# A change to a kernel

A Trainium2 kernel in Tile. Each change is traced through the code before it is run; then its result is given, and at the end why.

## The inputs

The reference program's inputs, by name, type and shape:

~~~text
x: float32 [12500, 256]
src: int32 [200000]
dst: int32 [200000]
L0_gnn_W_pre: float32 [256, 256]
L0_gnn_b_pre: float32 [256]
L0_gnn_W1: float32 [256, 256]
L0_gnn_b1: float32 [256]
L0_gnn_W2: float32 [256, 256]
L0_gnn_b2: float32 [256]
L0_gnn_W_post: float32 [256, 256]
L0_gnn_b_post: float32 [256]
L1_gnn_weight: float32 [256, 256]
L1_gnn_attn_l: float32 [4, 64]
L1_gnn_attn_r: float32 [4, 64]
~~~

## The kernel

This version passes the check below. Parts that the changes do not touch are left out, as marked.

~~~python
from contextlib import ExitStack
import concourse.bass as bass
import concourse.tile as tile
from concourse import mybir
from concourse._compat import with_exitstack
from concourse.masks import make_identity
F32 = mybir.dt.float32
BF16 = mybir.dt.bfloat16
I32 = mybir.dt.int32
AF = mybir.ActivationFunctionType
ALU = mybir.AluOpType
AX = mybir.AxisListType
PSUM = bass.MemoryType.PSUM
DRAM = bass.MemoryType.DRAM
P = 128
# ... lines 16 to 36 left out
):
    nc = tc.nc
    N, D = x.shape
    (E,) = src.shape
    H, C = attn_l.shape
    KC = D // P
    WT = 2
    WN = WT * P
    NW = -(-N // WN)
    NT = NW * WT
    ET = -(-E // P)
    EG = -(-ET // P)
    U = -(-E // (NW * P)) + 2
    assert EG * P >= ET + U and N <= E and D == H * C
    DA = D + 2 * H
    const = ctx.enter_context(tc.tile_pool(name="const", bufs=1))
    work = ctx.enter_context(tc.tile_pool(name="work", bufs=2))
    psum = ctx.enter_context(tc.tile_pool(name="psum", bufs=2, space=PSUM))
    dram = ctx.enter_context(tc.tile_pool(name="dram", bufs=1, space=DRAM))
# ... lines 56 to 71 left out
    rows = const.tile([P, NT, D], F32, name="rows")
# ... lines 73 to 80 left out
    with tc.tile_pool(name="prep", bufs=1) as prep:
# ... lines 82 to 136 left out
        ends = prep.tile([P, EG, NW], F32, name="ends")
        nc.vector.scalar_tensor_tensor(ends, number, 1.0, may, op0=ALU.add, op1=ALU.mult)
# ... lines 139 to 154 left out
    with tc.tile_pool(name="deg", bufs=1) as deg:
# ... lines 156 to 167 left out
        count = psum.tile([P, NT], F32, name="po")
        B = 16
        for t0 in range(0, ET, B):
            n = min(B, ET - t0)
            hot_p = deg.tile([P, B, P], BF16, name="hot_p", bufs=2)
            hot_t = deg.tile([P, B, NT], BF16, name="hot_t", bufs=2)
# ... lines 174 to 180 left out
        root = deg.tile([P, NT], F32, name="root")
        nc.scalar.activation(root, count, AF.Sqrt, bias=1.0)
        nc.vector.reciprocal(dinv, root)
    def load_x(w, name):
        t = work.tile([P, WT, D], F32, name=name, bufs=3)
        n0, n1 = w * WN, min((w + 1) * WN, N)
# ... lines 187 to 221 left out
    def to_table(ht, w_sb, w, table):
        for c in range(WT):
            po = psum.tile([P, D], F32, name="po")
            times(ht, w_sb, c, po)
            t = w * WT + c
            nc.vector.tensor_scalar(rows[:, t, :], po, dinv[:, t:t + 1], None, op0=ALU.mult)
        nc.gpsimd.dma_start(table[w * WN:(w + 1) * WN, :].rearrange("(c p) d -> p c d", p=P),
                            rows[:, w * WT:(w + 1) * WT, :])
    def add_edges(table):
        with tc.tile_pool(name="edges", bufs=2) as ep:
            for w in range(NW):
# ... lines 233 to 237 left out
                with tc.For_i(first, end, U) as t:
                    to = ep.tile([P, U], F32, name="to")
                    nc.vector.tensor_scalar(to, dst_t[:, bass.ds(t, U)], float(-w * WN), None,
                                            op0=ALU.add)
                    frm = ep.tile([P, U], I32, name="frm")
                    nc.vector.tensor_copy(frm, src_t[:, bass.ds(t, U)])
                    acc = [psum.tile([P, D], F32, name=f"acc{c}", bufs=1) for c in range(WT)]
                    for j in range(U):
                        got = ep.tile([P, D], F32, name="got", bufs=16)
                        nc.gpsimd.indirect_dma_start(
                            out=got, out_offset=None, in_=table[:],
                            in_offset=bass.IndirectOffsetOnAxis(ap=frm[:, j:j + 1], axis=0))
                        hot = ep.tile([P, WN], F32, name="hot", bufs=4)
                        nc.vector.tensor_scalar(hot, iota_n, to[:, j:j + 1], None,
                                                op0=ALU.is_equal)
# ... lines 253 to 255 left out
                    for c in range(WT):
                        r = rows[:, w * WT + c, :]
                        nc.vector.tensor_add(r, r, acc[c])
    def received(w, bias):
        h = work.tile([P, WT, D], F32, name="h")
        for c in range(WT):
            t = w * WT + c
            nc.vector.scalar_tensor_tensor(h[:, c, :], rows[:, t, :], dinv[:, t:t + 1], bias,
                                           op0=ALU.mult, op1=ALU.add)
        return h
    for w in range(NW):
# ... lines 267 to 273 left out
        for m in range(KC):
            nc.scalar.activation(h1[:, m, :], pm[:, m, :], AF.Identity, bias=bp[:, m:m + 1])
# ... lines 276 to 278 left out
    wo = load_w(w_post, "wo")
    b2r = load_row(b2, "b2r")
    bor = load_row(b_post, "bor")
    wg = const.tile([P, KC, DA], F32, name="wg")
    nc.scalar.dma_start(wg[:, :, :D], w_gat.rearrange("(k p) n -> p k n", p=P))
    for i, a in enumerate((attn_l, attn_r)):
        ar = load_row(a.rearrange("h c -> (h c)"), f"attn{i}")
        for k in range(KC):
            prod = work.tile([P, H, C], F32, name="prod")
            nc.vector.tensor_mul(prod.rearrange("p h c -> p (h c)"), wg[:, k, :D], ar)
            nc.vector.tensor_reduce(wg[:, k, D + i * H:D + (i + 1) * H], prod, AX.X, ALU.add)
# ... lines 290 to 293 left out
    for w in range(NW):
        xb = load_x(w, "xt")
        for c in range(WT):
            nc.gpsimd.tensor_tensor(xb[:, c, :], xb[:, c, :], bor, ALU.add)
        ht = relu_turned(received(w, b2r))
        for c in range(WT):
            po = psum.tile([P, D], F32, name="po")
            times(ht, wo, c, po)
            nc.vector.tensor_add(rows[:, w * WT + c, :], po, xb[:, c, :])
        ht = relu_turned(normed(rows[:, w * WT:(w + 1) * WT, :]))
        got = work.tile([P, WT, DA], F32, name="xa")
        for c in range(WT):
            pm = psum.tile([P, DA], F32, name="pm")
            times(ht, wg, c, pm)
            nc.scalar.activation(got[:, c, :], pm, AF.Copy)
        nc.sync.dma_start(table3[w * WN:(w + 1) * WN, :].rearrange("(c p) d -> p c d", p=P), got)
    G = 7
    left = table3[:].rearrange("n (a h) -> (n a) h", h=H)
    with tc.tile_pool(name="att", bufs=2) as ap:
        for t0 in range(0, NT, G):
            g = min(G, NT - t0)
            xa = ap.tile([P, G, DA], F32, name="xg", bufs=3)
            al = ap.tile([P, G, H], F32, name="al", bufs=3)
            for j in range(g):
                nc.gpsimd.indirect_dma_start(
                    out=xa[:, j, :], out_offset=None, in_=table3[:],
                    in_offset=bass.IndirectOffsetOnAxis(ap=dst_i[:, t0 + j:t0 + j + 1], axis=0))
                nc.gpsimd.indirect_dma_start(
                    out=al[:, j, :], out_offset=None, in_=left,
                    in_offset=bass.IndirectOffsetOnAxis(ap=al_i[:, t0 + j:t0 + j + 1], axis=0))
            s = ap.tile([P, G, H], F32, name="s")
            nc.vector.tensor_add(s[:, :g, :], al[:, :g, :], xa[:, :g, D + H:])
            nc.vector.scalar_tensor_tensor(s[:, :g, :], s[:, :g, :], SLOPE, s[:, :g, :],
                                           op0=ALU.mult, op1=ALU.max)
            m = ap.tile([P, G], F32, name="m")
            nc.vector.tensor_reduce(m[:, :g], s[:, :g, :], AX.X, ALU.max)
            nc.vector.tensor_sub(s[:, :g, :], s[:, :g, :],
                                 m[:, :g, None].to_broadcast([P, g, H]))
            nc.scalar.activation(s[:, :g, :], s[:, :g, :], AF.Exp)
            nc.vector.tensor_reduce(m[:, :g], s[:, :g, :], AX.X, ALU.add)
            nc.vector.reciprocal(m[:, :g], m[:, :g])
            nc.vector.tensor_mul(s[:, :g, :], s[:, :g, :],
                                 m[:, :g, None].to_broadcast([P, g, H]))
            res = ap.tile([P, G, D], F32, name="res", bufs=3)
            for j in range(g):
                part = ap.tile([P, H, C], F32, name="part")
                nc.vector.tensor_mul(part, xa[:, j, :D].rearrange("p (h c) -> p h c", h=H),
                                     s[:, j, :, None].to_broadcast([P, H, C]))
                mix = ap.tile([P, C], F32, name="mix")
                nc.vector.tensor_reduce(mix, part.rearrange("p h c -> p c h"), AX.X, ALU.add)
                nc.vector.tensor_add(res[:, j, :].rearrange("p (h c) -> p h c", h=H),
                                     rows[:, t0 + j, :].rearrange("p (h c) -> p h c", h=H),
                                     mix[:, None, :].to_broadcast([P, H, C]))
            n0, n1 = t0 * P, min((t0 + g) * P, N)
            k, r = divmod(n1 - n0, P)
            if k:
                nc.sync.dma_start(out[n0:n0 + k * P, :].rearrange("(c p) d -> p c d", p=P),
                                  res[:, :k, :])
            if r:
                nc.sync.dma_start(out[n0 + k * P:n1, :], res[:r, k, :])
def fast_path(
# ... lines 355 to 358 left out
    src: bass.AP,
# ... lines 360 to 365 left out
    b2: bass.AP,
    w_post: bass.AP,
    b_post: bass.AP,
# ... lines 369 to 372 left out
):
    nc = tc.nc
    N, D = x.shape
    (E,) = src.shape
    H, C = attn_l.shape
    KC = D // P
    J = 14
    CE = J * P
    NCH = -(-E // CE)
    NT = -(-N // P)
    assert D == H * C
    M = 112
    LAG = 96
    OFF = 2 * LAG + P
    BW = OFF + P
    D1 = D + 4
    DA = D + 2 * H
    DR = D + H
    G = 7
    NG = NT // G
    assert NG * G == NT
    nj = [min(J, -(-(E - c * CE) // P)) for c in range(NCH)]
    complete = [min(max((M * c - LAG) // P, 0), NT) for c in range(NCH)] + [NT]
    assert NCH <= P and complete[NCH - 1] >= NT - 2
    const = ctx.enter_context(tc.tile_pool(name="fconst", bufs=1))
    dram = ctx.enter_context(tc.tile_pool(name="fdram", bufs=1, space=DRAM))
    table1 = dram.tile([NT * P, D1], F32, name="ftable1")
    table2 = dram.tile([NT * P, D], F32, name="ftable2")
    kept_x = dram.tile([NT * P, D], F32, name="kept_x")
    AC = -(-N // CE)
    XW = (M * (AC - 1) + OFF + P - 1) // P + 1
# ... lines 404 to 409 stand in the diff
    nc.gpsimd.iota(iota_w, pattern=[[1, P]], base=0, channel_multiplier=0,
                   allow_small_or_imprecise_dtypes=True)
    eps = const.tile([P, 1], F32, name="feps")
    nc.vector.memset(eps, EPS)
    warm = const.tile([P, 1], F32, name="warm")
    nc.scalar.activation(warm, eps, AF.Sqrt)
    src_t = const.tile([P, NCH, J], I32, name="fsrc_t")
    to_t = const.tile([P, NCH, J], F32, name="to_t")
    offs = const.tile([1, NCH], I32, name="offs")
    dinv = const.tile([P, NT], F32, name="fdinv")
    dinv2 = const.tile([P, NT], F32, name="fdinv2")
    root_t = const.tile([NT, P], F32, name="root_t")
    base_b = const.tile([P, NCH], F32, name="base_b")
    row_i = const.tile([P, AC], I32, name="row_i")
    keeps = const.tile([NCH, 2], F32, name="keeps")
    counted = const.tile([1, 1], F32, name="fcounted")
    lane = const.tile([P, 1], F32, name="lane")
    nc.gpsimd.iota(lane, pattern=[[0, 1]], base=0, channel_multiplier=1,
                   allow_small_or_imprecise_dtypes=True)
    wf = const.tile([P, KC, D], F32, name="wf")
    bb = const.tile([2, D], F32, name="bb")
    with tc.tile_pool(name="fprep", bufs=1) as prep:
# ... lines 432 to 437 left out
        CP = [c_of[k + 1] - c_of[k] for k in range(NPT)]
        Q = [n // L for n in CP]
        I = J * max(Q)
        BLOCK = 4 * max(CP)
        JB = [min(BLOCK // n, J) for n in CP]
        NA = NT * P // LB
        AW = [(n * M + NL) // LB + 2 for n in CP]
        AW = [n + n % 2 for n in AW]
        assert all(n % L == 0 for n in CP) and M % LB == 0 and max(AW) <= 256
        a_of = [max(M * c - LAG, 0) // LB for c in c_of[:-1]]
        w_of = [0] + [((M * c - LAG) // P) // G * G for c in c_of[1:-1]] + [NT]
        last = E - (NCH - 1) * CE
        def load_edges(e, pad, name):
            t = prep.tile([NCH, CE], I32, name=name)
            if last < CE:
                nc.vector.memset(t[:, last:], pad)
            some = (NCH - 1) // 16 * 16
            for c0, c1 in ((0, some), (some, NCH - 1)):
                nc.sync.dma_start(t[c0:c1, :],
                                  e[c0 * CE:c1 * CE].rearrange("(c e) -> c e", e=CE))
            nc.sync.dma_start(t[NCH - 1:NCH, :last], e[None, (NCH - 1) * CE:])
# ... lines 459 to 468 left out
        def load_x(g):
            n0, n1 = g * G * P, min((g + 1) * G * P, N)
            xt = prep.tile([P, G, D1], F32, name="fxt", bufs=XB)
            nc.gpsimd.memset(xt[:, :, D:], 0.0)
            k, r = divmod(n1 - n0, P)
            if k < G:
                nc.gpsimd.memset(xt[:, k:, :], 0.0)
            nc.sync.dma_start(xt[:, :k, :D],
                              x[n0:n0 + k * P, :].rearrange("(c p) d -> p c d", p=P))
            if r:
                nc.sync.dma_start(xt[:r, k, :D], x[n0 + k * P:n1, :])
            xs.append(xt)
        XB = 11
        for g in range(XB):
            load_x(g)
            if g == 1:
                src_r = load_edges(src, 0, "fsrc_r")
# ... lines 486 to 511 left out
        low_i = prep.tile([NCH, J], I32, name="low_i")
        nc.vector.tensor_scalar(low_i, dst_r.rearrange("c (j e) -> c j e", e=P)[:, :, 0],
                                ~(LB - 1), None, op0=ALU.bitwise_and)
        low = prep.tile([NCH, J], F32, name="low")
        nc.vector.tensor_copy(low, low_i)
        near = prep.tile([NCH, CE], F32, name="near_f")
        nc.vector.tensor_tensor(near.rearrange("c (j e) -> c j e", e=P),
                                dst_r.rearrange("c (j e) -> c j e", e=P),
                                low[:, :, None].to_broadcast([NCH, J, P]), ALU.subtract)
        by_kq = prep.tile([NCH, NPT, max(Q)], F32, name="by_kq")
        nc.vector.tensor_reduce(by_kq, perm, AX.X, ALU.add)
        by_kl = prep.tile([NCH, NPT, L], F32, name="by_kl")
        nc.vector.tensor_reduce(by_kl, perm.rearrange("c k q l -> c k l q"), AX.X, ALU.add)
        low_q = [prep.tile([NCH, J, q], F32, name=f"low_q{k}") for k, q in enumerate(Q)]
        for k, q in enumerate(Q):
            nc.gpsimd.tensor_mul(low_q[k], low[:, :, None].to_broadcast([NCH, J, q]),
                                 by_kq[:, k, None, :q].to_broadcast([NCH, J, q]))
        base = prep.tile([NCH, 1], F32, name="base")
        nc.vector.tensor_copy(base, dst_r[:, 0:1])
        to_f = prep.tile([NCH, CE], F32, name="fto_f")
        nc.vector.tensor_scalar(to_f, dst_r, base, None, op0=ALU.subtract)
        near_t = prep.tile([P, J, NCH], BF16, name="near_t")
        deg = prep.tile([P, NT], F32, name="fdeg")
        root = prep.tile([P, NT], F32, name="froot")
# ... lines 536 to 542 left out
        mean_i = prep.tile([NCH, 1], I32, name="mean_i")
# ... lines 544 to 547 left out
        nc.gpsimd.tensor_scalar(off, off, float(P * NT), None, op0=ALU.min)
# ... lines 549 to 552 left out
        nc.gpsimd.tensor_scalar(keeps[:, 1:2], keeps[:, 1:2], float(NL), float(P), op0=ALU.add,
                                op1=ALU.min)
        nc.gpsimd.tensor_scalar(ok[:, 0:1], off, 0.0, None, op0=ALU.is_ge)
        nc.gpsimd.tensor_scalar(ok[:, 1:2], off, float(OFF), None, op0=ALU.is_le)
        for i in range(2):
            nc.gpsimd.tensor_mul(keeps[:, 0:1], keeps[:, 0:1], ok[:, i:i + 1])
        nc.gpsimd.tensor_scalar(off, off, 0.0, float(OFF), op0=ALU.max, op1=ALU.min)
        with tc.tile_pool(name="wpsum", bufs=2, space=PSUM) as psum:
            wpt = prep.tile([P, KC, D], F32, name="wpt")
            for k in range(KC):
# ... lines 563 to 566 left out
                nc.scalar.activation(wpt[:, k, :], pt, AF.Copy)
            for i in range(KC):
# ... lines 569 to 572 left out
                nc.scalar.activation(wf[:, i, :], pw, AF.Copy)
# ... lines 574 to 577 left out
            nc.scalar.activation(bb[:1, :], pw[:1, :], AF.Copy)
        with tc.tile_pool(name="fpsum", bufs=2, space=PSUM) as psum, \
                tc.tile_pool(name="cpsum", bufs=1, space=PSUM) as cpsum:
# ... lines 581 to 585 left out
            def turned(rows, t, copy):
                for j0 in range(0, J, 4):
                    n = min(4, J - j0)
                    pt = psum.tile([P, 4, NCH], F32, name="ft")
                    for j in range(j0, j0 + n):
                        nc.tensor.transpose(pt[:, j - j0, :], rows[:, j * P:(j + 1) * P],
                                            ident[:NCH, :NCH])
                    copy(t[:, j0:j0 + n, :], pt[:, :n, :])
            def by_act(o, i):
                nc.scalar.activation(o, i, AF.Copy)
            turned(near, near_t, by_act)
            a_bf = prep.tile([I, NPT, L], BF16, name="a_bf")
            pa = psum.tile([I, NPT, L], F32, name="ft")
            for k, q in enumerate(Q):
                nc.tensor.matmul(pa[:J * q, k, :], low_q[k].rearrange("c j q -> c (j q)"),
                                 by_kl[:, k, :], start=True, stop=True)
                nc.scalar.activation(a_bf[:J * q, k, :], pa[:J * q, k, :], AF.Copy,
                                     scale=1.0 / LB, bias=-float(a_of[k]))
            turned(to_f, to_t.rearrange("p c j -> p j c"), by_act)
            src_f = prep.tile([NCH, CE], F32, name="fsrc_f")
            def turn_src():
                nc.scalar.activation(src_f, src_r, AF.Copy)
                turned(src_f, src_t.rearrange("p c j -> p j c"), by_act)
            parts = {}
            def count_block(k, j0):
                m = min(JB[k], J - j0)
                n, q_n, rows = CP[k], Q[k], J * Q[k]
                hot = prep.tile([P, R * BLOCK], BF16, name="hot_r", bufs=2)
                hot = hot[:, :R * m * n].rearrange("p (r j c) -> p r j c", j=m, c=n)
                near = near_t[:, None, j0:j0 + m, c_of[k]:c_of[k + 1]]
                nc.vector.tensor_tensor(
                    hot, near.to_broadcast([P, R, m, n]),
                    iota_r[:, :, :m * n].rearrange("p r (j c) -> p r j c", c=n), ALU.is_equal)
                if j0 == 0:
                    parts[k] = cpsum.tile([I, R, L], F32, name="tiles", bufs=2)[:rows]
                for j in range(m):
                    for q in range(q_n):
                        i = (j0 + j) * q_n + q
                        nc.tensor.matmul(parts[k], slide[:, I - 1 - i:I - 1 - i + rows],
                                         hot[:, :, j, q * L:(q + 1) * L], start=(i == 0),
                                         stop=(i == rows - 1))
            def place(k):
                rows, aw = J * Q[k], AW[k]
                tiles = prep.tile([I, R, L], BF16, name="tiles_b", bufs=2)[:rows]
                nc.scalar.activation(tiles, parts[k], AF.Copy)
                hot = prep.tile([I, L * max(AW)], BF16, name="hot_n", bufs=2)
                hot = hot[:rows, :L * aw].rearrange("i (l a) -> i l a", a=aw)
                nc.vector.tensor_tensor(hot, a_bf[:rows, k, :, None].to_broadcast([rows, L, aw]),
                                        iota_a[:rows, :, :aw], ALU.is_equal)
# ... lines 635 to 647 left out
                for r0, a0 in ((0, w0 * BQ), (R, w0 * BQ - 1)):
                    a, end = max(a0, 0), a0 + nw * BQ
                    while a < end:
                        i, o = divmod(a, 512)
# ... lines 652 to 659 left out
            def stats(g):
# ... lines 661 to 666 left out
                nc.scalar.activation(sc[:, w0:w0 + G], mv[:, w0:w0 + G, 1], AF.Sqrt, bias=eps)
            def norms(k):
                w0, w1 = w_of[k], w_of[k + 1]
                nc.vector.tensor_scalar(deg[:, w0:w1], parts[k][:, :w1 - w0], 1.0, None,
                                        op0=ALU.add)
                nc.scalar.activation(root[:, w0:w1], deg[:, w0:w1], AF.Sqrt)
                nc.vector.reciprocal(sc[:, w0:w1], sc[:, w0:w1])
                nc.vector.reciprocal(dinv[:, w0:w1], root[:, w0:w1])
                nc.vector.tensor_mul(sc[:, w0:w1], sc[:, w0:w1], dinv[:, w0:w1])
                nc.vector.scalar_tensor_tensor(nb[:, w0:w1], mv[:, w0:w1, 0], -1.0, sc[:, w0:w1],
                                               op0=ALU.mult, op1=ALU.mult)
                to_scale.extend(range(w0 // G, w1 // G))
            to_scale = []
            def scale(both):
                g = to_scale.pop(0)
                t = xs[g]
                nc.gpsimd.tensor_copy(t[:, :, D], dinv[:, g * G:(g + 1) * G])
                for i in range(G):
                    w = g * G + i
                    h = t[:, i, :D]
                    if both and i % 2:
                        nc.vector.tensor_scalar(h, h, sc[:, w:w + 1], nb[:, w:w + 1],
                                                op0=ALU.mult, op1=ALU.add)
                        nc.vector.tensor_scalar(h, h, 0.0, None, op0=ALU.max)
                    else:
                        nc.scalar.activation(h, h, AF.Relu, bias=nb[:, w:w + 1],
# ... lines 693 to 695 left out
                if g + XB < NG:
                    load_x(g + XB)
            stats(0)
            blocks = [(k, j0) for k in range(NPT) for j0 in range(0, J, JB[k])]
            for s, (k, j0) in enumerate(blocks):
                count_block(k, j0)
                if s + 1 < NG:
                    stats(s + 1)
                if j0 + JB[k] >= J:
                    place(k)
                if k and (j0 == JB[k] or JB[k] >= J):
# ... lines 707 to 716 left out
        psum = wpsum.enter_context(tc.tile_pool(name="kpsum", bufs=1, space=PSUM))
        pk = psum.tile([1, 2, P], F32, name="ft")
        nc.tensor.transpose(pk[:, 0, :NCH], off, ident[:NCH, :NCH])
        nc.vector.tensor_copy(offs, pk[:, 0, :NCH])
        some = prep.tile([P, 1], F32, name="degs")
        nc.vector.tensor_reduce(some, deg, AX.X, ALU.add)
        nc.tensor.transpose(pk[:, 1, :], some, ident)
        nc.vector.tensor_reduce(counted, pk[:, 1, :], AX.X, ALU.add)
        nc.vector.tensor_scalar(counted, counted, float(E + NT * P), None, op0=ALU.is_equal)
        wide = prep.tile([NCH, P], F32, name="wide")
        nc.vector.tensor_copy(wide, base.to_broadcast([NCH, P]))
        pb = psum.tile([P, NCH], F32, name="fb")
        nc.tensor.matmul(pb, wide, ident[:NCH, :NCH], start=True, stop=True)
        nc.vector.tensor_copy(base_b, pb)
        nc.vector.tensor_scalar(row_i, base_b[:, :AC], lane, float(XW * P - 1), op0=ALU.add,
                                op1=ALU.min)
# ... lines 733 to 743 stand in the diff
        far = work.tile([P, 2, NCH], F32, name="far2", bufs=1)
        nc.vector.tensor_reduce(far[:, 0, :], to_t, AX.X, ALU.min)
        c, (n, r) = NCH - 1, divmod(last, P)
        nc.vector.tensor_reduce(far[:, 1, :c], to_t[:, :c, :], AX.X, ALU.max)
        nc.vector.tensor_reduce(far[:, 1, c:], to_t[:, c, None, :n], AX.X, ALU.max)
        if r:
            nc.vector.tensor_tensor(far[:r, 1, c:], far[:r, 1, c:], to_t[:r, c, n:n + 1], ALU.max)
        pt = psum.tile([P, KC + 1, P], F32, name="fpt", bufs=1)
        for i in range(2):
            nc.tensor.transpose(pt[:NCH, i, :], far[:, i, :], ident)
        ends = work.tile([NCH, 2], F32, name="far_ends", bufs=1)
        nc.vector.tensor_reduce(ends[:, 0:1], pt[:NCH, 0, :], AX.X, ALU.min)
        nc.vector.tensor_reduce(ends[:, 1:2], pt[:NCH, 1, :], AX.X, ALU.max)
        nc.vector.tensor_scalar(ends[:, 0:1], ends[:, 0:1], 0.0, None, op0=ALU.is_ge)
        nc.vector.tensor_tensor(ends[:, 1:2], ends[:, 1:2], keeps[:, 1:2], ALU.is_lt)
        nc.vector.tensor_mul(ends[:, 0:1], ends[:, 0:1], ends[:, 1:2])
        nc.vector.tensor_mul(ends[:, 0:1], ends[:, 0:1], keeps[:, 0:1])
        nc.tensor.transpose(pt[:1, 2, :NCH], ends[:, 0:1], ident[:NCH, :NCH])
        kept = work.tile([1, 1], F32, name="n_kept", bufs=1)
        nc.vector.tensor_reduce(kept, pt[:1, 2, :NCH], AX.X, ALU.add)
        nc.vector.tensor_add(kept, kept, counted)
        nc.vector.tensor_scalar(bad_row, kept, -1.0, float(NCH + 1), op0=ALU.mult, op1=ALU.add)
# ... lines 766 to 773 stand in the diff
            for k in range(KC):
                prod = work.tile([P, H, C], F32, name="fprod", bufs=1)
                nc.vector.tensor_mul(prod.rearrange("p h c -> p (h c)"), wg[:, k, :D], ar)
                nc.vector.tensor_reduce(wg[:, k, D + i * H:D + (i + 1) * H], prod, AX.X,
                                        ALU.add)
    def convolve(ep, table, stride, width, ahead, with_sum, psum, prepare, finish):
        state = {"w": 0, "n": 0}
        due, taken = [], {}
        new_rows = [max(min(P, NT * P - P * w - BW), 0) for w in range(NT)]
        def at(t, step, fills=None, then=None):
            d = {"t": t, "n": state["n"], "step": step, "fills": fills, "then": then}
            state["n"] += 1
            due.append(d)
            return d
        def do(d):
            if d in due:
                due.remove(d)
                if d["fills"]:
                    if taken.get(d["fills"]) is not None:
                        do(taken[d["fills"]])
                    taken[d["fills"]] = d["then"]
# ... lines 795 to 801 left out
        def new_buf():
            buf = work.tile([P, KC, BW], F32, name="buf", bufs=4)
            sbuf = work.tile([1, BW], F32, name="sbuf", bufs=4) if with_sum else None
            return buf, sbuf
        def load_rows(n0, n):
# ... lines 807 to 809 left out
            nc.sync.dma_start(s[:n, :], table[n0:n0 + n, :])
            return s
        def turn_sums(rows, i, v):
            for k in range(KC):
                nc.tensor.transpose(v["pt"][:, i * KC + k, :], rows[:, k * P:(k + 1) * P], ident)
            if with_sum:
                nc.tensor.transpose(v["ps"][:, i, :], rows[:, D:D + 1], ident)
        def new_turned(v):
            v["pt"] = psum.tile([P, 2 * KC, P], F32, name="fturn", bufs=1)
            if with_sum:
                v["ps"] = psum.tile([1, 2, P], F32, name="fsum", bufs=1)
        state["buf"] = new_buf()
        for n0 in range(0, BW, P):
            v, n = {}, min(P, BW - n0)
            new_turned(v)
            turn_sums(load_rows(n0, n), 0, v)
            nc.vector.tensor_copy(state["buf"][0][:, :, n0:n0 + n], v["pt"][:, :KC, :n])
            if with_sum:
                nc.vector.tensor_copy(state["buf"][1][:, n0:n0 + n], v["ps"][:, 0, :n])
        def ready(w):
            if w < NT:
# ... lines 831 to 838 stand in the diff
            nc.vector.tensor_tensor(h[:, :n, :], iota_p[:, None, :].to_broadcast([P, n, P]),
                                    to_t[:, c, :n, None].to_broadcast([P, n, P]), ALU.is_equal)
            return h
        def close(c, acc, t):
            sb = work.tile([P, width], F32, name="fsums", bufs=3)
            nc.scalar.activation(sb, acc, AF.Copy)
            v = {}
            near = c + 3 >= NCH
            def turn(_):
                new_turned(v)
                turn_sums(sb, 0, v)
                if complete[c + 1] > state["w"] and state["next"][1] is not None:
                    turn_sums(state["next"][1], 1, v)
            def add(now):
                buf, sbuf = state["buf"]
                off = nc.values_load(offs[0:1, c:c + 1], engines=(mybir.EngineType.DVE,),
                                     min_val=0, max_val=OFF,
                                     skip_runtime_bounds_check_because="clamped on the chip")
                b = buf[:, :, bass.ds(off, P)]
                nc.vector.tensor_add(b, b, v["pt"][:, :KC, :])
                if with_sum:
                    b = sbuf[:, bass.ds(off, P)]
                    nc.vector.tensor_add(b, b, v["ps"][:, 0, :])
                shift(now)
            def shift(now):
                w = state["w"]
                if w == complete[c + 1]:
# ... lines 866 to 872 stand in the diff
                    if rows is None:
                        nc.vector.memset(nxt[:, :, BW - P:], 0.0)
                    else:
                        nc.vector.tensor_copy(nxt[:, :, BW - P:], v["pt"][:, KC:, :])
                    if with_sum:
                        nc.vector.tensor_copy(nxs[:, :BW - P], sbuf[:, P:])
                        if rows is None:
                            nc.vector.memset(nxs[:, BW - P:], 0.0)
                        else:
                            nc.vector.tensor_copy(nxs[:, BW - P:], v["ps"][:, 1, :])
                    state["buf"] = nxt, nxs
                then = None
                for i, (o, step, fills) in reversed(list(enumerate(steps))):
                    then = at(now + (i + 1 if near else o), lambda _, step=step: step(), fills, then)
                state["w"] += 1
                ready(w + 1)
                if state["w"] < complete[c + 1]:
                    shift(now)
            at(t + (1 if c + 1 == NCH else 4 if near else 8), turn)
            at(t + (2 if c + 1 == NCH else 6 if near else 13), add)
        tiles = [(c, j) for c in range(NCH) for j in range(nj[c])]
        hots = {0: hot_of(0)}
        for t, (c, j) in enumerate(tiles):
            if j == 0:
                acc = psum.tile([P, width], F32, name="facc", bufs=2 if not with_sum else 3)
            if j == 0:
                gots = ep.tile([P, J, stride], F32, name="fgot", bufs=ahead)
            got = gots[:, j, :]
            nc.gpsimd.indirect_dma_start(
                out=got, out_offset=None, in_=table[:],
                in_offset=bass.IndirectOffsetOnAxis(ap=src_t[:, c, j:j + 1], axis=0))
# ... lines 904 to 911 left out
    def in_psum(psum, w, name, shape, other, other_shape, bufs=1):
        if w + 1 < NT:
            return psum.tile(shape, F32, name=name, bufs=1)
        return psum.tile(other_shape, F32, name=other, bufs=bufs)
    def fills(w, name):
        return name if w + 1 < NT else name + "_last"
    def prepare1(work, w):
        fs = work.tile([2, P], F32, name="fins", bufs=4)
        nc.sync.dma_start(fs[1:2, :], root_t[w:w + 1, :])
        return fs
    def finish1(work, psum, w, buf, sbuf, fs):
        nc.vector.tensor_copy(fs[:1, :], sbuf[:, :P])
        v = {}
        def d():
            po = v["po"] = in_psum(psum, w, "fpo", [P, D], "facc", [P, D + 1], 3)[:, :D]
            for k in range(KC):
                nc.tensor.matmul(po, buf[:, k, :P], wf[:, k, :], start=(k == 0), stop=False)
            nc.tensor.matmul(po, fs, bb, start=False, stop=True)
        def e():
            o = work.tile([P, D], F32, name="fo", bufs=3)
            nc.scalar.activation(o, v["po"], AF.Relu, scale=dinv2[:, w:w + 1])
            nc.scalar.dma_start(table2[w * P:(w + 1) * P, :], o)
            if w == 0:
                load_late(work)
                check_chunks(work, psum)
        return [(6, d, fills(w, "fpo")), (10, e, None)]
    with tc.tile_pool(name="psum1", bufs=1, space=PSUM) as psum, \
# ... lines 939 to 973 stand in the diff
                                           op0=ALU.mult, op1=ALU.add)
            nc.sync.dma_start(kept_x[w * P:(w + 1) * P, :], x2)
            st = work.tile([P, 6], F32, name="st2")
            nc.vector.bn_stats(st, x2)
            mv = v["mv"] = work.tile([P, 2], F32, name="mv2")
            nc.vector.bn_aggr(mv, st)
            v["sc"] = work.tile([P, 1], F32, name="sc2")
            nc.scalar.activation(v["sc"], mv[:, 1:2], AF.Sqrt, bias=eps)
        def h():
            nc.vector.reciprocal(v["sc"], v["sc"])
            v["nb"] = work.tile([P, 1], F32, name="nb2")
            nc.vector.scalar_tensor_tensor(v["nb"], v["mv"][:, 0:1], -1.0, v["sc"],
                                           op0=ALU.mult, op1=ALU.mult)
            v["h"] = work.tile([P, D], F32, name="h2")
            nc.scalar.activation(v["h"], v["x2"], AF.Relu, bias=v["nb"], scale=v["sc"])
        def i():
            pt = v["pt2"] = in_psum(psum, w, "fpt", [P, KC, P], "fturn", [P, 2 * KC, P])
            for k in range(KC):
                nc.tensor.transpose(pt[:, k, :], v["h"][:, k * P:(k + 1) * P], ident)
        def k():
            v["ht"] = work.tile([P, KC, P], F32, name="ht2")
# ... lines 995 to 1014 stand in the diff
        nc.sync.dma_start(to_all, dst[c * CE:(c + 1) * CE].partition_broadcast(P))
        return to_all
    def turn_hots(pool, c, to_all, bufs):
        hot_t[c] = pool.tile([P, CE], F32, name="hot_t", bufs=bufs)
        nc.vector.tensor_scalar(hot_t[c], to_all, base_b[:, c:c + 1], lane,
# ... lines 1020 to 1093 stand in the diff
                                  res[:, :k, :])
# ... lines 1095 to 1102 stand in the diff
                mix(g - 2)
def kernel_body(tc, *args):
    nc = tc.nc
    with tc.tile_pool(name="flag", bufs=1) as flag:
        bad = flag.tile([1, 1], I32, name="bad")
        with ExitStack() as ctx:
            with tc.manual_schedule():
                fast_path(ctx, tc, bad, *args)
        n_bad = nc.values_load(bad[0:1, 0:1], min_val=0, max_val=1 << 20,
                               skip_runtime_bounds_check_because="a count of chunks")
        with tc.If(n_bad > 0):
            with ExitStack() as ctx:
                general_path(ctx, tc, *args)
_INS = ['x', 'src', 'dst', 'L0_gnn_W_pre', 'L0_gnn_b_pre', 'L0_gnn_W1', 'L0_gnn_b1', 'L0_gnn_W2',
# ... lines 1117 to 1136 left out
~~~

## The check

Each version is built for the chip and then run in the instruction-level simulator with its race detector on. The run must end, and the outputs must be finite and agree with the reference within bounds. A version can fail by a data race, a semaphore race, a deadlock, NaN or inf, wrong values, a read of memory that it has not written, or a refusal by the build. The simulator fills memory that was never written with NaN and refuses most reads of bytes that still belong to an earlier tile. Tile gives a tile its slot at its first write; tiles of one tag take their slots in the order in which the code first writes them, while other ready work may be reordered; a deadlock over slots is found when the kernel is built.

## Change 1, to the kernel above

~~~diff
--- before.py
+++ after.py
@@ -404,6 +404,9 @@
     assert AC * J == NT and AC * CE <= E and XW < NT
     table_r = dram.tile([XW * P, DR], F32, name="table_r")
     table_l = dram.tile([NT * P, H], F32, name="table_l")
+    LW = 3
+    table_e = dram.tile([NT * P, H], F32, name="table_e")
+    roots = dram.tile([NT, P], F32, name="roots")
     ident = const.tile([P, P], F32, name="fident")
     make_identity(nc, ident)
     iota_w = const.tile([P, P], F32, name="iota_w")
@@ -733,11 +736,12 @@
         pr = psum.tile([NT, P], F32, name="fr")
         nc.tensor.transpose(pr, root, ident)
         nc.vector.tensor_copy(root_t, pr)
+        nc.sync.dma_start(roots, root_t)
         wpsum.close()
     wb = const.tile([P, KC, D], F32, name="fwb")
     wo = const.tile([P, KC, D], F32, name="fwo")
-    b2r = const.tile([1, D], F32, name="fb2r")
-    bor = const.tile([1, D], F32, name="fbor")
+    b2c = const.tile([P, KC], F32, name="fb2c")
+    bob = const.tile([P, D], F32, name="fbob")
     wg = const.tile([P, KC, DA], F32, name="fwg")
     def check_chunks(work, psum):
         last = E - (NCH - 1) * CE
@@ -766,8 +770,8 @@
     def load_late(work):
         for t, w in ((wb, w2), (wo, w_post), (wg[:, :, :D], w_gat)):
             nc.scalar.dma_start(t, w.rearrange("(k p) n -> p k n", p=P))
-        nc.scalar.dma_start(b2r, b2[None, :])
-        nc.scalar.dma_start(bor, b_post[None, :])
+        nc.scalar.dma_start(b2c, b2.rearrange("(k p) -> p k", p=P))
+        nc.scalar.dma_start(bob, b_post.partition_broadcast(P))
         for i, a in enumerate((attn_r, attn_l)):
             ar = work.tile([P, D], F32, name="far", bufs=1)
             nc.scalar.dma_start(ar, a.rearrange("h c -> (h c)").partition_broadcast(P))
@@ -831,8 +835,12 @@
                 n = new_rows[w]
                 state["next"] = prepare(w), load_rows(P * w + BW, n) if n else None
         ready(0)
-        iota_p = psum.tile([P, P], F32, name="iota_p", bufs=1)
+        const_p = psum.tile([P, P if with_sum else P + D], F32, name="iota_p", bufs=1)
+        iota_p = const_p[:, :P]
         nc.vector.tensor_copy(iota_p, iota_w)
+        if not with_sum:
+            state["bias"] = const_p[:, P:]
+            nc.vector.tensor_copy(state["bias"], bob)
         def hot_of(c):
             n = nj[c]
             h = ep.tile([P, J, P], F32, name="fhot", bufs=3)
@@ -866,7 +874,7 @@
                     return
                 buf, sbuf = state["buf"]
                 pre, rows = state["next"]
-                steps = finish(w, buf, sbuf, pre)
+                steps = finish(w, buf, sbuf, pre, state.get("bias"))
                 if w + 1 < NT:
                     nxt, nxs = new_buf()
                     nc.vector.tensor_copy(nxt[:, :, :BW - P], buf[:, :, P:])
@@ -939,35 +947,38 @@
             tc.tile_pool(name="edges1", bufs=1) as ep, \
             tc.tile_pool(name="fwork1", bufs=2) as work:
         convolve(ep, table1, D1, D + 1, 4, True, psum, lambda w: prepare1(work, w),
-                 lambda w, b, s, pre: finish1(work, psum, w, b, s, pre))
+                 lambda w, b, s, pre, _: finish1(work, psum, w, b, s, pre))
     def prepare2(work, w):
         n = min(P, N - w * P)
-        rm = work.tile([1, P], F32, name="rm", bufs=4)
-        nc.sync.dma_start(rm, root_t[w:w + 1, :])
-        xb = work.tile([P, D], F32, name="fxb", bufs=4)
+        rb = work.tile([P, P], F32, name="rb", bufs=4)
+        nc.sync.dma_start(rb, roots[w:w + 1, :].rearrange("a p -> (a p)").partition_broadcast(P))
+        xb = work.tile([P, D], F32, name="fxb", bufs=3)
         if n < P:
             nc.vector.memset(xb, 0.0)
         nc.sync.dma_start(xb[:n, :], x[w * P:w * P + n, :])
-        return rm, xb
-    def finish2(work, psum, w, buf, pre):
-        v = {"rm": pre[0], "x": pre[1]}
+        return rb, xb
+    def finish2(work, psum, w, buf, pre, bias):
+        v = {"root": pre[0], "x": pre[1]}
         def d():
             pz = in_psum(psum, w, "fpz", [P, D], "facc", [P, D], 2)
             pz = v["pz"] = pz.rearrange("p (k n) -> p k n", k=KC)
             for m in range(KC):
                 for k in range(KC):
                     nc.tensor.matmul(pz[:, m, :], wb[:, k, m * P:(m + 1) * P], buf[:, k, :P],
-                                     start=(k == 0), stop=False)
-                nc.tensor.matmul(pz[:, m, :], b2r[:, m * P:(m + 1) * P], v["rm"],
-                                 start=False, stop=True)
+                                     start=(k == 0), stop=(k == KC - 1))
         def e():
+            y = work.tile([P, KC, P], F32, name="fy", bufs=1)
+            for m in range(KC):
+                nc.vector.scalar_tensor_tensor(y[:, m, :], v["root"], b2c[:, m:m + 1],
+                                               v["pz"][:, m, :], op0=ALU.mult, op1=ALU.add)
             v["z"] = work.tile([P, KC, P], F32, name="fz", bufs=2)
-            nc.scalar.activation(v["z"], v["pz"], AF.Relu)
+            nc.scalar.activation(v["z"], y, AF.Relu)
+            nc.vector.tensor_add(v["x"], v["x"], bias)
         def f():
             po = v["po"] = in_psum(psum, w, "fpo", [P, D], "facc", [P, D], 2)
             for m in range(KC):
-                nc.tensor.matmul(po, v["z"][:, m, :], wo[:, m, :], start=(m == 0), stop=False)
-            nc.tensor.matmul(po, v["rm"], bor, start=False, stop=True)
+                nc.tensor.matmul(po, v["z"][:, m, :], wo[:, m, :], start=(m == 0),
+                                 stop=(m == KC - 1))
         def g():
             x2 = v["x2"] = work.tile([P, D], F32, name="fx2", bufs=3)
             nc.vector.scalar_tensor_tensor(x2, v["po"], dinv[:, w:w + 1], v["x"],
@@ -995,20 +1006,37 @@
             nc.scalar.activation(v["ht"], v["pt2"][:, :KC, :], AF.Copy)
         d0 = 0 if w < XW else DR
         def q():
-            px = in_psum(psum, w, "fpx", [P, DA], "iota_p", [P, P])
+            px = in_psum(psum, w, "fpx", [P, DA], "iota_p", [P, P + D])
             px = v["px"] = px[:, d0:] if w + 1 < NT else px[:, :H]
             for k in range(KC):
                 nc.tensor.matmul(px, v["ht"][:, k, :], wg[:, k, d0:],
                                  start=(k == 0), stop=(k == KC - 1))
         def r():
-            xa = work.tile([P, DA], F32, name="fxa")
+            if w < NT - LW:
+                xa = work.tile([P, DA], F32, name="fxa")
+            else:
+                xa = lates[w]
             nc.scalar.activation(xa[:, d0:], v["px"], AF.Copy)
             nc.scalar.dma_start(table_l[w * P:(w + 1) * P, :], xa[:, DR:])
+            if w < NT - LW:
+                nc.scalar.dma_start(table_e[w * P:(w + 1) * P, :], xa[:, DR:])
             if w < XW:
                 nc.scalar.dma_start(table_r[w * P:(w + 1) * P, :], xa[:, :DR])
-        return [(6, d, fills(w, "fpz")), (8, e, None), (12, f, fills(w, "fpo")), (14, g, None),
-                (16, h, None), (20, i, fills(w, "fpt")), (22, k, None),
-                (26, q, fills(w, "fpx")), (28, r, None)]
+        steps = [(6, d, fills(w, "fpz")), (8, e, None), (12, f, fills(w, "fpo")), (14, g, None),
+                 (16, h, None), (20, i, fills(w, "fpt")), (22, k, None),
+                 (26, q, fills(w, "fpx")), (28, r, None)]
+        t = w - FROM
+        if 0 <= t < J:
+            if t == 0:
+                own_rows(0)
+            def ends():
+                px = v["ends"] = in_psum(psum, w, "fpx", [P, DA], None, None)[:, :DR]
+                nc.tensor.matmul(px, hot_t[0][:, t * P:(t + 1) * P], rows[0], start=True,
+                                 stop=True)
+            def copied():
+                nc.scalar.activation(early[t // G][:, t % G, :], v["ends"], AF.Copy)
+            steps += [(32, ends, "fpx"), (34, copied, None)]
+        return steps
     hot_t = {}
     def load_ends(pool, c, bufs):
         to_all = pool.tile([P, CE], I32, name="to_all", bufs=bufs)
@@ -1020,74 +1048,110 @@
                                 op0=ALU.subtract, op1=ALU.is_equal)
     ap = ctx.enter_context(tc.tile_pool(name="fatt", bufs=2))
     rows = [ap.tile([P, DR], F32, name="rows", bufs=AC) for c in range(AC)]
-    EARLY = 3
+    EARLY = 2
+    FROM = 40
+    assert J % G == 0 and FROM > XW + 2 and FROM + J < NT - LW
+    lates = {w: ap.tile([P, DA], F32, name="fxl", bufs=LW) for w in range(NT - LW, NT)}
+    early = [ap.tile([P, G, DR], F32, name="fxe", bufs=J // G) for g in range(J // G)]
+    hot_l = [ap.tile([P, CE], F32, name="hot_l", bufs=LW) for i in range(LW)]
+    def own_rows(c):
+        nc.gpsimd.indirect_dma_start(
+            out=rows[c], out_offset=None, in_=table_r[:],
+            in_offset=bass.IndirectOffsetOnAxis(ap=row_i[:, c:c + 1], axis=0))
     with tc.tile_pool(name="psum2", bufs=1, space=PSUM) as psum, \
             tc.tile_pool(name="edges2", bufs=1) as ep, \
             tc.tile_pool(name="fwork2", bufs=2) as work:
         for c in range(EARLY):
             turn_hots(ap, c, load_ends(work, c, 1), EARLY)
+        none = work.tile([P, LW, H], F32, name="none", bufs=1)
+        nc.vector.memset(none, 0.0)
+        nc.sync.dma_start(table_e[(NT - LW) * P:, :].rearrange("(w p) h -> p w h", p=P), none)
+        from_all = work.tile([P, CE], I32, name="to_all", bufs=1)
+        nc.sync.dma_start(from_all, src[:CE].partition_broadcast(P))
+        for i in range(LW):
+            nc.vector.tensor_scalar(hot_l[i], from_all, float((NT - LW + i) * P), lane,
+                                    op0=ALU.subtract, op1=ALU.is_equal)
         convolve(ep, table2, D, D, 4, False, psum, lambda w: prepare2(work, w),
-                 lambda w, b, s, pre: finish2(work, psum, w, b, pre))
-        for c in range(AC):
-            nc.gpsimd.indirect_dma_start(
-                out=rows[c], out_offset=None, in_=table_r[:],
-                in_offset=bass.IndirectOffsetOnAxis(ap=row_i[:, c:c + 1], axis=0))
+                 lambda w, b, s, pre, bias: finish2(work, psum, w, b, pre, bias))
+        for c in range(1, AC):
+            own_rows(c)
     with tc.tile_pool(name="fmixes", bufs=2) as mp, \
             tc.tile_pool(name="apsum", bufs=1, space=PSUM) as psum:
         late = {c: load_ends(mp, c, AC - EARLY) for c in range(EARLY, AC)}
         ends, kept = {}, {}
+        groups = [(t, G) for t in range(0, NT - G, G)] + [(NT - G, 4), (NT - 3, 3)]
+        assert G == 7 and J % G == 0
         def keep(g):
+            t0, n = groups[g]
             kept[g] = mp.tile([P, G, D], F32, name="fxr", bufs=3)
-            nc.sync.dma_start(kept[g], kept_x[g * G * P:(g + 1) * G * P, :].rearrange(
+            nc.sync.dma_start(kept[g][:, :n, :], kept_x[t0 * P:(t0 + n) * P, :].rearrange(
                 "(c p) d -> p c d", p=P))
+        def missing(g):
+            px = psum.tile([P, G, H], F32, name="lacks", bufs=1)
+            for i in range(G):
+                t = groups[g][0] + i
+                for k in range(LW):
+                    nc.tensor.matmul(px[:, i, :], hot_l[k][:, t * P:(t + 1) * P],
+                                     lates[NT - LW + k][:, DR:], start=(k == 0),
+                                     stop=(k == LW - 1))
+            return px
         def ends_of(g):
+            t0, n = groups[g]
+            if t0 < J:
+                ends[g] = early[g]
+                if g + 1 == J // G and 1 in late:
+                    turn_hots(mp, 1, late[1], AC - EARLY)
+                return
             xa = ends[g] = mp.tile([P, G, DR], F32, name="fxg", bufs=4)
-            for i in range(G):
-                c, j = divmod(g * G + i, J)
+            for i in range(n):
+                c, j = divmod(t0 + i, J)
                 if j == 0 and c + 1 in late:
                     turn_hots(mp, c + 1, late[c + 1], AC - EARLY)
-                px = psum.tile([P, DR], F32, name="fends", bufs=3)
+                px = psum.tile([P, DR], F32, name="fends", bufs=2)
                 nc.tensor.matmul(px, hot_t[c][:, j * P:(j + 1) * P], rows[c], start=True,
                                  stop=True)
                 nc.scalar.activation(xa[:, i, :], px, AF.Copy)
         def mix(g):
-            xa, xr, t0 = ends.pop(g), kept.pop(g), g * G
+            (t0, n), xa, xr = groups[g], ends.pop(g)[:, :groups[g][1], :], kept.pop(g)
+            xr = xr[:, :n, :]
             al = mp.tile([P, G, H], F32, name="fal", bufs=4)
-            for i in range(G):
+            for i in range(n):
                 c, j = divmod(t0 + i, J)
                 nc.gpsimd.indirect_dma_start(
-                    out=al[:, i, :], out_offset=None, in_=table_l[:],
+                    out=al[:, i, :], out_offset=None, in_=(table_l if c else table_e)[:],
                     in_offset=bass.IndirectOffsetOnAxis(ap=src_t[:, c, j:j + 1], axis=0))
-            s = mp.tile([P, G, H], F32, name="fs")
-            nc.vector.tensor_add(s, al, xa[:, :, D:])
+            s = mp.tile([P, G, H], F32, name="fs")[:, :n, :]
+            nc.vector.tensor_add(s, al[:, :n, :], xa[:, :, D:])
+            if t0 < J:
+                nc.vector.tensor_add(s, s, missing(g))
             nc.vector.scalar_tensor_tensor(s, s, SLOPE, s, op0=ALU.mult, op1=ALU.max)
-            m = mp.tile([P, G], F32, name="fm")
+            m = mp.tile([P, G], F32, name="fm")[:, :n]
             nc.vector.tensor_reduce(m, s, AX.X, ALU.max)
-            nc.vector.tensor_sub(s, s, m[:, :, None].to_broadcast([P, G, H]))
+            nc.vector.tensor_sub(s, s, m[:, :, None].to_broadcast([P, n, H]))
             nc.scalar.activation(s, s, AF.Exp)
             nc.vector.tensor_reduce(m, s, AX.X, ALU.add)
             nc.vector.reciprocal(m, m)
-            share = psum.tile([P, G, H], F32, name="share", bufs=1)
-            nc.vector.tensor_mul(share, s, m[:, :, None].to_broadcast([P, G, H]))
+            share = psum.tile([P, G, H], F32, name="share", bufs=1)[:, :n, :]
+            nc.vector.tensor_mul(share, s, m[:, :, None].to_broadcast([P, n, H]))
             xh = xa[:, :, :D].rearrange("p g (h c) -> p g h c", h=H)
             h2 = H // 2
-            near = mp.tile([P, h2, G, C], F32, name="near")
+            near = mp.tile([P, h2, G, C], F32, name="near")[:, :, :n, :]
             far = psum.tile([P, h2, 512], F32, name="far", bufs=1)
-            far = far[:, :, :G * C].rearrange("p h (g c) -> p h g c", c=C)
+            far = far[:, :, :n * C].rearrange("p h (g c) -> p h g c", c=C)
             for v, o in ((near, 0), (far, h2)):
                 nc.vector.tensor_mul(v.rearrange("p h g c -> p g h c"), xh[:, :, o:o + h2, :],
-                                     share[:, :, o:o + h2, None].to_broadcast([P, G, h2, C]))
-            some = mp.tile([P, G, C], F32, name="some")
+                                     share[:, :, o:o + h2, None].to_broadcast([P, n, h2, C]))
+            some = mp.tile([P, G, C], F32, name="some")[:, :n, :]
             nc.vector.tensor_add(some, near[:, 0], far[:, 0])
-            more = psum.tile([P, G, C], F32, name="more", bufs=1)
+            more = psum.tile([P, G, C], F32, name="more", bufs=1)[:, :n, :]
             nc.vector.tensor_add(more, near[:, 1], far[:, 1])
-            mixed = psum.tile([P, G, C], F32, name="fmix", bufs=1)
+            mixed = psum.tile([P, G, C], F32, name="fmix", bufs=1)[:, :n, :]
             nc.vector.tensor_add(mixed, some, more)
-            res = mp.tile([P, G, D], F32, name="fres", bufs=2)
+            res = mp.tile([P, G, D], F32, name="fres", bufs=2)[:, :n, :]
             nc.vector.tensor_add(res.rearrange("p g (h c) -> p g h c", h=H),
                                  xr.rearrange("p g (h c) -> p g h c", h=H),
-                                 mixed[:, :, None, :].to_broadcast([P, G, H, C]))
-            n0, n1 = t0 * P, min((t0 + G) * P, N)
+                                 mixed[:, :, None, :].to_broadcast([P, n, H, C]))
+            n0, n1 = t0 * P, min((t0 + n) * P, N)
             k, r = divmod(n1 - n0, P)
             if k:
                 nc.sync.dma_start(out[n0:n0 + k * P, :].rearrange("(c p) d -> p c d", p=P),
@@ -1095,8 +1159,8 @@
             if r:
                 nc.sync.dma_start(out[n0 + k * P:n1, :], res[:r, k, :])
         assert H == 4
-        for g in range(NG + 2):
-            if g < NG:
+        for g in range(len(groups) + 2):
+            if g < len(groups):
                 keep(g)
                 ends_of(g)
             if g >= 2:
~~~

### Trace

1. Hunks in order.
 - DRAM tiles `table_e` and `roots` are added.
 - `root_t` is stored to `roots`; `b2c` [P, KC] and `bob` [P, D] replace `b2r` and `bor`.
 - `iota_p` becomes `const_p`, widened by D in the second convolution to hold the bias; `finish` gets a fifth argument.
 - `prepare2` and `finish2` use `rb` [P, P], `fxb` with 3 buffers and `fy`; biases move from TensorE to VectorE.
 - `r()` writes `lates` and `table_e`; steps `ends` and `copied` are added for windows 40 to 53.
 - Pool `fatt` gets `fxl`, `fxe`, `hot_l`; `EARLY` goes from 3 to 2.
 - The mix stage gets uneven groups, `missing`, and `lacks` in PSUM; `fends` goes from 3 to 2.

2. Sizes. `pt[:1, 2, :NCH]` on a `[P, KC + 1, P]` tile needs KC >= 2. The `fturn` tile `[P, 2 * KC, P]` is 2048 bytes at KC = 2; at KC = 3 it and others would pass a bank, with all eight in use (step 3). So D = 256, H = 4, C = 64, DA = 264, DR = 260, CE = 1792. `XB = 11` loads with `load_x(g)`, and g = 10 starts at row 8960, so N > 8960. With `AC * J == NT` and `NG * G == NT`, NT is a multiple of 14 above 70. The smallest is NT = 84, AC = 6. `complete[NCH - 1] >= NT - 2` gives 112(NCH-1) - 96 >= 10496, so NCH >= 96. XW = 1007 // 128 + 1 = 8. The new assert holds: 40 > 10 and 54 < 81.

3. PSUM. Second convolution: `facc` 2, `fturn`, `iota_p` (384 fp32, 1536 bytes), `fpz`, `fpo`, `fpt`, `fpx` make 8 banks. Mix: `lacks` 1, `fends` 2, `share` 1, `far` 2, `more` 1, `fmix` 1 make 8. Both fit.

4. Does `q` of window 83 overwrite the bias while it is needed? It takes the slot of `iota_p` with `[P, P + D]`. The last bias read, `nc.vector.tensor_add(v["x"], v["x"], bias)`, is in `e` of window 83, step 2 of nine; `q` is step 8. The release precedes the write.

5. Operands. `scalar_tensor_tensor(y..., v["root"], b2c..., v["pz"]...)` has one PSUM tensor input, as has the bias add; the Trainium skill's PSUM page allows one. The algebra keeps its value: root·b2 is added in feature-major form, and dinv·root·bor equals `bob`. Each `pz` group now stops at `k == KC - 1` and starts at k = 0; the groups run one after the other, so no open sum is cleared.

6. `fxb` with three buffers: away from the last chunks, window w+3 is first written at the shift of w+2, at least about 28 tiles after the shift of w, while `g` reads at +14. At the end with NCH = 96, window 80 shifts at tile(93)+6 and its `g` runs at +10. Window 83's load comes in the last chunk's shift, after chunk 94 too. No slot cycle appears.

7. Early ends. `own_rows(0)` runs at window 40; `table_r` is written for w < 8, long before. `ends` at +32 uses `fpx` after `r` at +28 and before the next window's `q` at about +42. `early[t // G]` gets all 14 slices.

8. `table_e`: windows 0 to 80 come from `r`, rows from 81·128 from `none`, so all rows are written. For c = 0 the gather gives zero for the last three windows and `missing` adds `hot_l[k]` times `lates[...][:, DR:]`, which `r` writes from column d0 = DR. Padded lanes stem from zeroed x rows and finite biases. Groups are 11 of 7, then (77, 4) and (81, 3): 84 tiles. No gap.

9. SBUF during the second convolution, bytes per partition. Constants (step 10) about 24,300. `fatt`: rows 6·1056 = 6336, `hot_t` 14336, `hot_l` 21504, `fxl` 3168, `fxe` 2·7296 = 14592, together 59,936. `edges2`: 21504 + 57344 = 78,848. `fwork2`: about 42,400 plus the `load_rows` tile, whose buffer count is left out (2048 to 4096). The total is 207,500 to 209,600, under 212,992 (208 KiB, which the Trainium skill's SBUF page gives as about the usable size).

10. SBUF in the mix stage. `fatt` is entered on `ctx`, so it is still open beside `fmixes`. Constants: `fsrc_t` and `to_t` 2·5376 = 10752; `wf`, `fwb`, `fwo` 6144; `fwg` 2112; `bb` and `fbob` 2048; `fident` and `iota_w` 1024. That is 22,080. The smaller ones (`root_t`, `base_b`, `offs`, `dinv`, others) bring it to about 24,300.
 `fmixes`: `late = {c: load_ends(mp, c, AC - EARLY) ...}` now takes AC - EARLY = 4 slots of 7168, and `turn_hots(mp, ..., AC - EARLY)` another 4: 57,344. `fxr` 3·7168 = 21504. `fxg` 4·7280 = 29120. `near` 2·3584 = 7168. `some` 3584. `fres` 14336. `fal`, `fs`, `fm` 728. Sum 133,784.
 `fatt` without padding is 59,808. So 133,784 + 59,808 + 22,080 = 215,672, already above 212,992 by 2,680, and about 218,000 with the small constants.

11. Check against the old code: `fatt` was 6240 + 21504, `fmixes` 43008 + 76,440, constants about 25,000; about 172,000, which fits. The change adds 32 KB to `fatt` and 14 KB to `fmixes`. Could anything be freed? `hot_l` and `fxe` are read in the mix stage by `missing` and `mix`, so `fatt` cannot be closed earlier, and no printed line closes the constants. A larger NT only increases the sum. Slots are reserved per tag as bufs times size, so the four `to_all` and four `hot_t` count in full.

12. Ordering, PSUM, values and slot order all close. What remains is the mix stage's space, over the usable size by some 5 KB on sizes that follow from printed asserts, and met at build time before anything runs. The uncertainty is the exact limit, stated only as about 208 KiB. The forecast is a refusal by the build for lack of SBUF. Were the space enough, the riskiest access would be the bias in `const_p`, closed by step 4.

Verdict before the run: the build refuses it (chance of passing: 30 in 100).

### Result

The version was refused by the build.

~~~text
ValueError: Not enough space for pool "fmixes" with 144.8125 kb per partition, max_allocated=0 in MemoryType.SB. There was 122.53125 kb per partition left
  Pool allocated at kernel.py:1078
  line 1198, in kernel: kernel_body(tc, *args)
  line 1170, in kernel_body: with tc.tile_pool(name="flag", bufs=1) as flag:
~~~

## Trying a fix

Step 10 found it: `fmixes` asks 148,288 bytes with 125,472 left, 22,816 short; its 133,784 assumed AC = 6, AC = 7 plus 32-byte padding matches. A repair must bound `to_all` and `hot_t`, loading in turn; `hot_l` and `fxe` are still read.

~~~diff
--- before.py
+++ after.py
@@ -1078,5 +1078,6 @@
     with tc.tile_pool(name="fmixes", bufs=2) as mp, \
             tc.tile_pool(name="apsum", bufs=1, space=PSUM) as psum:
-        late = {c: load_ends(mp, c, AC - EARLY) for c in range(EARLY, AC)}
+        LOADS, HOTS = 3, 2
+        late = {c: load_ends(mp, c, LOADS) for c in range(EARLY, min(EARLY + LOADS, AC))}
         ends, kept = {}, {}
         groups = [(t, G) for t in range(0, NT - G, G)] + [(NT - G, 4), (NT - 3, 3)]
@@ -1101,5 +1102,5 @@
                 ends[g] = early[g]
                 if g + 1 == J // G and 1 in late:
-                    turn_hots(mp, 1, late[1], AC - EARLY)
+                    turn_hots(mp, 1, late[1], HOTS)
                 return
             xa = ends[g] = mp.tile([P, G, DR], F32, name="fxg", bufs=4)
@@ -1107,5 +1108,7 @@
                 c, j = divmod(t0 + i, J)
                 if j == 0 and c + 1 in late:
-                    turn_hots(mp, c + 1, late[c + 1], AC - EARLY)
+                    turn_hots(mp, c + 1, late[c + 1], HOTS)
+                    if c + 1 + LOADS < AC:
+                        late[c + 1 + LOADS] = load_ends(mp, c + 1 + LOADS, LOADS)
                 px = psum.tile([P, DR], F32, name="fends", bufs=2)
                 nc.tensor.matmul(px, hot_t[c][:, j * P:(j + 1) * P], rows[c], start=True,
~~~

Three `to_all` and two `hot_t` slots remove 35,840 bytes, leaving `fmixes` at 112,448 against 125,472. New slot waits look back only: chunk c + 4 loads after chunk c + 1 is turned, and chunk c + 1 turns after the matmuls of chunk c - 1. The second convolution's pools, about 121,000 to 125,400 bytes, are tight but come before `fmixes`. The main risk is a fault that the refusal hid, in slot order or values. Chance of passing: 77 in 100.

The patched version passed the check.

The run confirms that the pools fit and that no race, deadlock or wrong value appears; the patched version was not run on a chip. The patch cures the fault and gives up the up-front loads of chunks 5 and 6. "A repair must bound" both tags is too strong: `HOTS = 2` with `fxg` at three slots saves 28,800 bytes. The second convolution's total rests on left-out `load_rows` lines.

## Why change 1 failed

Space decides the case: pools open together share one partition's bytes, and each tag counts as bufs times its padded size. The rule comes from the build's refusal.

Before the change, `EARLY` was 3, so `to_all` and `hot_t` took four slots each in `fmixes`, and `fatt`, open on `ctx`, held neither `fxl`, `fxe` nor `hot_l`. That smaller sum protected these lines.

On a chip. The build refuses this version, so no program exists and nothing reaches a chip.

The trace in hindsight. The trace took NT = 84, the smallest value that the asserts and the `XB = 11` loads allow; the message's figure gives AC = 7, NT = 98. False from that:

- Step 2: "XW = 1007 // 128 + 1 = 8"; 1119 // 128 + 1 = 9. "40 > 10" is 40 > 11 and "54 < 81" is 54 < 95. "10496" is 12,288, so "NCH >= 96" is NCH >= 112.
- Step 4: "window 83" is window 97.
- Step 6: windows 80 and 83 are windows 94 and 97, and "NCH = 96" cannot hold, since NCH is at least 112.
- Step 7: "w < 8" is w < 9.
- Step 8: "11 of 7, then (77, 4) and (81, 3)"; 13 of 7, then (91, 4) and (95, 3). "windows 0 to 80", "81·128" and "84 tiles" are windows 0 to 94, 95·128 and 98 tiles.
- Step 9: "6·1056 = 6336" is 7 · 1056 = 7392, so "59,936" is 60,992. The constants grow with NCH as well, so "207,500 to 209,600" is too low by at least 2,848.
- Step 10: "AC - EARLY = 4" is 5; "57,344" is 71,680; "Sum 133,784" is 148,288 with padding. "2·5376 = 10752" is at least 2 · 6272 = 12,544, "22,080" at least 23,872, and "59,808" is 60,848, so "215,672", "2,680" and "218,000" are all too low.
- Step 11: "6240" is 7280 and "43008" is 57,344, so "about 172,000" is nearer 190,000. "the four `to_all` and four `hot_t`" are five and five.
- Step 12: "some 5 KB" is 22,816 bytes, and the printed asserts give only bounds for the sizes that depend on AC and NCH.

The patched version's pass bears out the trace on ordering, values and PSUM. Step 9 leaned on a left-out tile.

To carry over. When a change moves a constant that sets buffer counts, as `EARLY` does in `AC - EARLY`, or enlarges a pool that stays open, add up all pools open together at the later stage, with each tag counted as bufs times its padded size.
